# A change to a kernel

A Trainium2 kernel in raw Bass. Each change is traced through the code before it is run; then its result is given, and at the end why.

## The inputs

From the reference program:

~~~python
kernel_name = 'mk_gnn_resnorm_d1_gnn_r32_ecaa13'
_drawn_inputs = setup_inputs
def setup_inputs(seed: int=0):
    np.random.seed(seed)
    _w = jnp.asarray
    def _rec_inputs():
        import jax
        import jax.numpy as jnp
        _gk = jax.random.key(seed)
        x = -7.329e-05 + 0.9999 * jax.random.normal(jax.random.fold_in(_gk, 1), (50000, 512), jnp.float32)
        _s = jax.random.randint(jax.random.fold_in(_gk, 2), (12500,), 0, 50000, jnp.int32)
        _d = jax.random.randint(jax.random.fold_in(_gk, 3), (12500,), 0, 50000, jnp.int32)
        _loop = jnp.arange(50000, dtype=jnp.int32)
        src = jnp.concatenate([_s, _d, _loop])
        dst = jnp.concatenate([_d, _s, _loop])
        _o = jnp.argsort(dst, stable=True)
        src = src[_o]
        dst = dst[_o]
        return (x, src, dst)
    x, src, dst = _rec_inputs()
    def _L0_gnn_setup():
        import jax, jax.numpy as jnp
        import numpy as np
        N = 3125
        E = 25000
        D_IN = 512
        D_OUT = 512
        EPS = 1e-05
        key = jax.random.key(seed)
        k = jax.random.split(key, 7)
        x = jax.random.normal(k[0], (N, D_IN), dtype=jnp.float32)
        edge_index = jax.random.randint(k[1], (2, E), 0, N, dtype=jnp.int64)
        W_l = jax.random.normal(k[2], (D_OUT, D_IN), dtype=jnp.float32) * 0.02
        b_l = jnp.zeros((D_OUT,), dtype=jnp.float32)
        W_r = jax.random.normal(k[3], (D_OUT, D_IN), dtype=jnp.float32) * 0.02
        gamma = jnp.ones((D_OUT,), dtype=jnp.float32)
        beta = jnp.zeros((D_OUT,), dtype=jnp.float32)
        return {'x': x, 'edge_index': edge_index, 'W_l': W_l, 'b_l': b_l, 'W_r': W_r, 'gamma': gamma, 'beta': beta}
    _L0_gnn_all = _L0_gnn_setup()
    _L0_gnn_in = {k: v for k, v in _L0_gnn_all.items() if k in ('W_l', 'b_l', 'W_r', 'gamma', 'beta')}
    del _L0_gnn_all
    return {'x': x, 'src': src, 'dst': dst, 'L0_gnn_W_l': _L0_gnn_in['W_l'], 'L0_gnn_b_l': _L0_gnn_in['b_l'], 'L0_gnn_W_r': _L0_gnn_in['W_r'], 'L0_gnn_gamma': _L0_gnn_in['gamma'], 'L0_gnn_beta': _L0_gnn_in['beta']}
def setup_inputs(seed=0):
    import zlib
    import numpy as np
    out = dict(_drawn_inputs(seed))
    spreads = {'L0_gnn_b_l': (0.0, 0.1), 'L0_gnn_gamma': (1.0, 0.2), 'L0_gnn_beta': (0.0, 0.1)}
    factors = {}
    for name, (base, spread) in spreads.items():
        noise = np.random.default_rng([zlib.crc32(name.encode()), seed]).standard_normal(out[name].shape)
        drawn = base * np.exp(spread * noise) if base else spread * noise
        out[name] = jnp.asarray(drawn.astype(out[name].dtype))
    for name, factor in factors.items():
        out[name] = (out[name] * factor).astype(out[name].dtype)
    return out
~~~

## The kernel

This version passes the check below. Parts that the changes do not touch are left out, as marked.

~~~python
from contextlib import ExitStack
import concourse.bass as bass
from concourse import mybir
ALU = mybir.AluOpType
ACT = mybir.ActivationFunctionType
AX = mybir.AxisListType
F32 = mybir.dt.float32
F32R = mybir.dt.float32r
BF16 = mybir.dt.bfloat16
I32 = mybir.dt.int32
U32 = mybir.dt.uint32
P = 128
TG = 5
GR = TG * P
PW = 2 * P
WIN = 10
HW = (6, 7)
HOTS = sum(HW)
H1 = WIN - HW[1]
FRONT = 8
EARLY = 2
BEHIND = 1
REACH = 3
LAG = 3
EMPTY = 1 << 16
EPS = 1e-5
NB2 = 9
def largest_divisor(n, most):
    return max(k for k in range(1, most + 1) if n % k == 0)
def kernel_body(
    nc, x, xT_whole, xT_part, src, dst, wT_l, b_l, wT_r, gamma, beta, out
):
    N, D = x.shape
    E = src.shape[0]
    KC = D // P
    G = N // GR
    LAST = N - G * GR
    U = G
    TILES = -(-N // P)
    LAST_ROWS = N - (TILES - 1) * P
    EB = largest_divisor(E, P)
    NB = E // EB
    BP = largest_divisor(NB, P)
    BC = NB // BP
    HALF = WIN // 2 * U
    assert D == KC * P and KC * P == 512 and 0 < LAST <= P and N + 2 * P < EMPTY and HALF <= 512
    assert G % 2 == 0 and (G - FRONT) % 2 == 0 and WIN * EB >= PW and G > FRONT + 8 and NB2 < G - 2
    CW = D + 8
    sum_dram = nc.dram_tensor("sum_scratch", (N, CW), F32).ap()
    mean_dram = nc.dram_tensor("mean_scratch", (N, D), F32).ap()
    h_dram = nc.dram_tensor("h_scratch", (N + 2 * P, D), F32).ap()
    def rows_in(g):
        return LAST if isinstance(g, int) and g == G else P
    def tiles_in(g):
        return 1 if isinstance(g, int) and g == G else TG
    def group_of(t, g):
        if isinstance(g, int) and g == G:
            return t[G * GR:N, :]
        return t[bass.ds(g * GR, GR), :].rearrange("(p t) f -> p t f", t=TG)
    def part_of(tile, g):
        return tile[0:LAST, 0, :] if isinstance(g, int) and g == G else tile
    def stored(g):
        return 8 * (g - g % 2) + 16
    with ExitStack() as ctx:
        def sem(name):
            return ctx.enter_context(nc.semaphore(name))
        def allocator(stack, side="left"):
            return lambda name, shape, dt: stack.enter_context(nc.sbuf_tensor(name, shape, dt, side=side))
        def ps(name):
            return ctx.enter_context(nc.psum_tensor(name, [P, 512], F32))
# ... lines 71 to 103 left out
        si = s1("si", [P, 4, 2], U32)
        wgt = s1("wgt", [P, 4, 2], F32)
        ndeg = s1("ndeg", [P, 4, 2], F32)
        zero = ExitStack()
# ... lines 108 to 116 left out
        before = s0("before", [BP, BC, U], BF16)
# ... lines 118 to 141 left out
        right = ExitStack()
        sr = allocator(right, "right")
        acc1 = sr("acc1", [P, TG, D], F32)
        acc2 = sr("acc2", [P, TG, D], F32)
        hs = sr("hs", [P, 2, TG, D], F32)
        dT_hi = [sr(f"dT_hi{h}", [P, KC, P], F32R) for h in range(2)]
        dT_lo = [sr(f"dT_lo{h}", [P, KC, P], F32R) for h in range(2)]
        general = ExitStack()
        sg = allocator(general, "right")
        e_src = sg("e_src", [P, 1], U32)
        e_dst = sg("e_dst", [P, 1], U32)
        e_row = sg("e_row", [P, P], U32)
        e_dst_f = sg("e_dst_f", [P, 1], F32)
        e_row_f = sg("e_row_f", [P, P], F32)
        iota_0 = sg("iota_0", [P, P], F32)
        part_g = sg("part_g", [P, 1], F32)
        same = sg("same", [P, P], F32)
        earlier = sg("earlier", [P, P], F32)
        repeated = sg("repeated", [P, 1], F32)
        e_write = sg("e_write", [P, 1], U32)
        e_x = sg("e_x", [P, CW], F32)
        e_sum = sg("e_sum", [P, CW], F32)
        e_count = sg("e_count", [P, 1], F32)
        general.close()
        xn = sr("xn", [P, 2, D], F32)
        xf = sr("xf", [P, 2, 2, D], F32)
        xe = sr("xe", [P, D], F32)
        xe_hi = sr("xe_hi", [P, D], F32R)
        xe_lo = sr("xe_lo", [P, D], F32R)
        dd = sr("dd", [P, 2, D], F32)
        zz = sr("zz", [P, 2, D], F32)
        spread = sr("spread", [P, PW], F32R)
        hot = sr("hot", [P, HOTS, P], BF16)
        hotx = sr("hotx", [P, WIN, P], BF16)
        right.close()
        one.close()
        s2 = allocator(ctx)
        EARLY2, KEPT = 2, 6
        hx = s2("hx", [P, NB2, 2, TG, D], F32)
        places = (0, 1, 3, 4, 5, 6, 2, 7, 8)
        hb = [hx[:, i, 0] for i in places]
        xb = [hx[:, i, 1] for i in places]
        bn = [hb[NB2 - 1][:, i, :] for i in range(5)]
        sum2 = s2("sum2", [P, 4, 8], F32)
        ssq2 = s2("ssq2", [P, 4, 8], F32)
        nm2 = s2("nm2", [P, 4, 8], F32)
        sd2 = s2("sd2", [P, 4, 8], F32)
        rs2 = s2("rs2", [P, 4, 8], F32)
        nr2 = s2("nr2", [P, 4, 8], F32)
        pd = [ps("pd0"), ps("pd1")]
        pe_, px, pz, psl, p6, p7 = (ps(n) for n in ("pe", "px", "pz", "psl", "p6", "p7"))
        banks = [(pe_, px), (pz, psl), (p6, p7)]
        spread_to, turned = (pe_, p6), (px, p7)
        turn = [pe_, px, pz, psl, *pd]
        inverse = [p7[:, 8 * r:8 * r + 8] for r in range(4)]
        s_wl_in, s_wr_in, s_src, s_dst, s_vec = (sem(n) for n in (
            "wl_loaded", "wr_loaded", "src_loaded", "dst_loaded", "vec_loaded"))
        s_pad, s_const, s_pool0 = sem("padding_set"), sem("constants_ready"), sem("pool_step")
        s_wc, s_wch, s_wcl, s_wlh, s_wll = (sem(n) for n in ("wc_summed", "wc_hi", "wc_lo", "wl_hi", "wl_lo"))
        s_pv, s_gv = sem("vector_step"), sem("general_vector_step")
        s_tot, s_base, s_before, s_first, s_pick = (sem(n) for n in (
            "blocks_counted", "blocks_summed", "blocks_before", "first_blocks", "picks_ready"))
        s_cast, s_parts, s_win, s_got = (sem(n) for n in ("parts_cast", "parts_ready", "windows_picked", "windows_copied"))
        s_slot0, s_rank, s_member, s_xrank = (sem(n) for n in (
            "slots_marked", "slots_ranked", "extras_marked", "extras_ranked"))
        s_cov, s_covs, s_flag, s_clear = (sem(n) for n in (
            "edges_covered", "cover_summed", "left_over_ready", "sums_cleared"))
        s_xt = [sem(f"xT_loaded{b}") for b in range(2)]
        s_xh, s_xlp, s_xld = sem("x_hi_ready"), sem("x_lo_by_pool"), sem("x_lo_by_vector")
        s_dm, s_ev = sem("h_summed"), sem("h_copied")
        s_st = [sem(f"h_stored{b}") for b in range(2)]
        s_hot, s_slot, s_ct, s_idx, s_wgt = (sem(n) for n in (
            "one_hots_built", "slots_filled", "slots_copied", "indices_ready", "weights_ready"))
        s_is = sem("index_steps")
        s_gn = [sem(f"rows_gathered{h}") for h in range(2)]
        s_gf = [sem(f"neighbours_gathered{h}") for h in range(2)]
        s_ge = sem("extras_gathered")
        s_go = sem("gather_allowed")
        s_t, s_xeh, s_xel, s_spread = (sem(n) for n in (
            "differences_begun", "extras_hi", "extras_lo", "spread_ready"))
        s_e, s_d, s_x, s_dh, s_dl, s_z, s_ze = (sem(n) for n in (
            "extras_spread", "differences_ready", "differences_transposed", "dT_hi_ready", "dT_lo_ready",
            "z_summed", "z_copied"))
        s_sc = [sem(f"z_added{h}") for h in range(2)]
        s_sl = [sem(f"h_loaded{b}") for b in range(2)]
        s_sl_end = [sem(f"h_end_loaded{i}") for i in range(3)]
        s_a1, s_sq, s_a2 = sem("sums_taken"), sem("squares_ready"), sem("squares_taken")
        s_fz, s_fzd = sem("dump_cleared"), sem("dump_set")
        s_zero, s_zf, s_blk, s_sle, s_eq, s_er, s_sg, s_ss, s_sp, s_sa, s_scg = (sem(n) for n in (
            "zeros_ready", "general_sums_cleared", "block_free", "edges_loaded", "same_row_steps", "repeats_found",
            "sources_gathered", "sums_gathered", "block_summed", "sums_added", "sums_scattered"))
        s_ml, s_mc, s_mm, s_ms, s_mnext = (sem(n) for n in (
            "sums_loaded", "mean_steps", "means_ready", "means_stored", "means_written"))
        s_c = [sem(f"general_{n}") for n in ("loaded", "difference", "transposed", "hi", "lo", "product", "added",
                                             "stored", "squared", "taken")]
        s_done, s_bs, s_b1, s_b2, s_bnr = (sem(n) for n in (
            "phase_one_done", "columns_summed", "bn_vector", "bn_scalar", "bn_ready"))
        s_h2 = [sem(f"h2_loaded{i}") for i in range(NB2)]
        s_h2e = sem("h2_end_loaded")
        s_x2 = [sem(f"x2_loaded{i}") for i in range(NB2)]
        s_os = [sem(f"out_stored{i}") for i in range(NB2)]
        s_mul, s_add, s_y, s_nm, s_q2, s_sd, s_rs, s_oa, s_od, s_on = (sem(n) for n in (
            "scaled", "shifted", "y_ready", "mean_ready", "squares2_ready", "deviation_ready", "offset_ready",
            "normalised_by_act", "inverse_ready", "normalised_by_dve"))
        block = ctx.enter_context(nc.Block())
        def lo_by_dve(g):
            return KC * g - KC * FRONT + 1
        def turns():
            return range(-EARLY, G + LAG + 1)
        later = [(g, t) for g in range(FRONT, G + 1) for t in range(tiles_in(g))]
        def tiles_by(u):
            if u < 0:
                return TG * (u + EARLY + 1)
            return min(len(later), TG * EARLY - (TG * EARLY - len(later)) * (u + 1) // (U - REACH))
        def tiles_at(u):
            return later[tiles_by(u - 1):tiles_by(u)]
        def lows(u, places):
            return lambda place: [g + 1 for i, (later_by, at) in enumerate(places) if at == place
                                  for n, (g, t) in enumerate(tiles_at(u - later_by)) if n == i and t == 2 and g < G]
        def pair_at(u):
            return u if 0 <= u < U else None
        def sums_of(g):
            return h_out[:, g % 2] if isinstance(g, int) and G - 2 <= g < G else hs[:, g % 2]
        def read_back(g):
            return s_sl_end[g - G + 2] if isinstance(g, int) and g >= G - 2 else s_sl[g % 2]
        def sums_at(u):
            return u - LAG if 0 <= u - LAG <= G else None
        def fine(k):
            return k < 1 or k >= G - 1
        def pieces(k):
            return ((0, 2), (2, TG)) if k == G - 1 else ((0, tiles_in(k)),)
        def scales(k):
            return [(t, t + 1) for t in range(tiles_in(k))] if k < 2 or fine(k) else [(0, tiles_in(k))]
        def scaled(k, t):
            return sum(len(scales(j)) for j in range(k)) + 1 + [a <= t < b for a, b in scales(k)].index(True)
        def means(k, t):
            return sum(tiles_in(j) if fine(j) else 1 for j in range(k)) + 1 + (t if fine(k) else 0)
        def by_vector(k):
            return k in (G - 2, G)
        def by_act(k):
            return sum(tiles_in(j) for j in range(k + 1) if not by_vector(j))
        def piece_of(t, k, a, b):
            return group_of(t, k)[:, a:b, :] if k < G else group_of(t, k)
        def piece(tile, k, a, b):
            return tile[:, a:b, :] if k < G else part_of(tile, k)
        @block.sync
        def _(sp):
            def load_xT(g):
                b = g % 2 if isinstance(g, int) else None
                sp.dma_start(raw[:, b, :, 0:LAST] if g == G else raw[:, b],
                             xT_part if g == G else xT_whole[g]).then_inc(s_xt[b], 16)
            load_xT(0)
            for s, w, m in ((s_wl_in, wT_l, 0), (s_wr_in, wT_r, 1)):
                sp.dma_start(w_raw[:, m], w.rearrange("(c p) f -> p c f", p=P)).then_inc(s, 16)
            load_xT(1)
            with nc.allow_non_contiguous_dma(reason="three short vectors, to each partition"):
                for m, v in enumerate((b_l, gamma, beta)):
                    sp.dma_start(vec_b[:, m], v.rearrange("(o f) -> o f", o=1).to_broadcast([P, D])).then_inc(s_vec, 16)
            sp.wait_ge(s_fz, 1)
            for h in range(2):
                sp.dma_start(h_dram[N + h * P:N + h * P + P, :], scale_b[:]).then_inc(s_fzd, 16)
            def after_group(g, b):
                if not isinstance(g, int) or g + 2 <= G:
                    sp.wait_ge(s_dm, TG * g + TG)
                    if isinstance(g, int) and g + 2 == G:
                        sp.dma_start(raw[:, b, :, 0:LAST], xT_part).then_inc(s_xt[b], 16)
                    else:
                        sp.dma_start(raw[:, b], xT_whole[g + 2]).then_inc(s_xt[b], 16)
                sp.wait_ge(s_ev, TG * g + tiles_in(g))
                sp.dma_start(group_of(h_dram, g), part_of(h_out[:, b], g)).then_inc(s_st[b], 16)
            for g in range(FRONT):
                after_group(g, g % 2)
            def load_sums(g):
                b = g % 2
                sp.wait_ge(s_st[b], stored(g))
                last = min(g + BEHIND, U - 1)
                for h in range(2):
                    sp.wait_ge(s_sc[h], 16 * (last + 1))
                if G - 2 <= g < G:
                    sp.wait_ge(s_st[0], stored(G))
                    sp.wait_ge(s_st[1], stored(G - 1))
                elif g >= 2:
                    sp.wait_ge(s_a2, g - 1 if g < G else G - 3)
                sp.dma_start(part_of(sums_of(g), g), group_of(h_dram, g)).then_inc(read_back(g), 16)
            def load2_h(k):
                i = k % NB2
                if k >= NB2:
                    sp.wait_ge(s_os[i], 16 * (k // NB2))
                for a, b in pieces(k):
                    sp.dma_start(piece(hb[i], k, a, b), piece_of(h_dram, k, a, b)).then_inc(s_h2[i] if a == 0 else s_h2e, 16)
            def load2_x(k):
                i = k % NB2
                sp.dma_start(part_of(xb[i], k), group_of(x, k)).then_inc(s_x2[i], 16)
            def load2(first, end):
                for k in range(first, end):
                    load2_h(k)
                    load2_x(k)
            sp.wait_ge(s_flag, 1)
            with sp.If(sp.value_load(left_over[0:1, 0:1], min_val=0, max_val=1) > 0):
                with sp.Fori(0, (G - FRONT) // 2 - 1) as q:
                    for b in range(2):
                        after_group(2 * q + (FRONT + b), b)
                for g in range(G - 2, G + 1):
                    after_group(g, g % 2)
# ... lines 346 to 360 left out
                def mean_tile(d, n):
                    rows = bass.ds(d * P, n)
                    sp.dma_start(e_sum[0:n, :], sum_dram[rows, :]).then_inc(s_ml, 16)
                    sp.wait_ge(s_mm, d + 1)
                    sp.dma_start(mean_dram[rows, :], e_x[0:n, 0:D]).then_inc(s_ms, 16)
                    sp.wait_ge(s_ms, 16 * d + 16)
                    sp.sem_inc(s_mnext, 1)
# ... lines 368 to 373 left out
                def correct(g):
                    sp.dma_start(part_of(hs[:, 0], g), group_of(mean_dram, g)).then_inc(s_c[0], 16)
                    sp.dma_start(part_of(hs[:, 1], g), group_of(x, g)).then_inc(s_c[0], 16)
                    sp.dma_start(part_of(h_out[:, 0], g), group_of(h_dram, g)).then_inc(s_c[0], 16)
                    sp.wait_ge(s_c[6], TG * g + tiles_in(g))
                    sp.dma_start(group_of(h_dram, g), part_of(h_out[:, 0], g)).then_inc(s_c[7], 16)
                    sp.wait_ge(s_c[7], 16 * g + 16)
                    sp.sem_inc(s_mnext, 1)
# ... lines 382 to 388 left out
            with sp.Else():
                for u in turns():
                    for g, t in tiles_at(u):
                        if t == tiles_in(g) - 1:
                            after_group(g, g % 2)
                    if sums_at(u + 1) is not None:
                        load_sums(sums_at(u + 1))
                    if u == U - 1:
# ... lines 397 to 408 left out
            def store2(k):
                i = k % NB2
                for a, b in pieces(k):
                    if by_vector(k):
                        sp.wait_ge(s_on, 1 + (k == G) * TG + b - 1)
                    else:
                        sp.wait_ge(s_oa, by_act(k) - tiles_in(k) + b)
                    sp.dma_start(piece_of(out, k, a, b), piece(hb[i], k, a, b)).then_inc(s_os[i], 16)
# ... lines 417 to 422 left out
            for i in range(NB2):
                sp.wait_ge(s_os[i], 16 * sum(len(pieces(k)) for k in range(i, G + 1, NB2)))
        @block.tensor
        def _(pe):
# ... lines 427 to 447 left out
            def sum_blocks():
                pe.wait_ge(s_const, 2)
                pe.wait_ge(s_tot, 1)
                pe.matmul(psl[0:BP, 0:BC], tri[0:BP, 0:BP], tot_b[:], start=True, stop=False)
                for s in range(1, BC):
                    last = pe.matmul(psl[0:BP, s:BC], ones_b[0:BP, 0:BP], tot_b[:, 0:BC - s], start=False, stop=s == BC - 1)
                last.then_inc(s_base, 1)
            def find_first():
                pe.wait_ge(s_before, 1)
                for c in range(BC):
                    last = pe.matmul(p6[:, 0:U], ones_b[0:BP, :], before[:, c, :], start=c == 0, stop=c == BC - 1)
                last.then_inc(s_first, 1)
# ... lines 460 to 473 left out
            def half(t, j):
                return t[0:EB, j * WIN // 2:(j + 1) * WIN // 2, :].rearrange("p w u -> p (w u)")
            def rank_slots():
                pe.wait_ge(s_slot0, 1)
                pe.wait_ge(s_got, 14)
                for j in range(2):
                    last = pe.matmul(banks[0][j][0:EB, 0:HALF], tri[0:EB, 0:EB], half(b2["slot"], j), start=True, stop=True)
                last.then_inc(s_rank, 1)
            def rank_extras():
                pe.wait_ge(s_member, 1)
                for j in range(2):
                    pe.matmul(banks[1][j][0:EB, 0:HALF], tri[0:EB, 0:EB], half(b2["member"], j), start=True, stop=False)
                    last = pe.matmul(banks[1][j][0:EB, 0:HALF], ones_b[0:EB, 0:EB], half(b2["sofar"], j),
                                     start=False, stop=True)
                last.then_inc(s_xrank, 1)
            def sum_cover():
                pe.wait_ge(s_cov, 1)
                pe.matmul(p6[0:1, 0:1], cov[0:EB, 0:1], ones_ff[0:EB, 0:1], start=True, stop=False)
                pe.matmul(p6[0:1, 0:1], qs[0:BP, :], ones_ff[0:BP, 0:1], start=False, stop=True).then_inc(s_covs, 1)
# ... lines 493 to 505 left out
            def fill_slots(u):
                pe.wait_ge(s_hot, u + 1)
                pe.wait_ge(s_ct, u + 1)
                for h in range(2):
                    for i in range(HW[h]):
                        pe.matmul(psl[:, 8 * h:8 * h + 6], hot[0:EB, HW[0] * h + i, :], vals[0:EB, i + H1 * h, u, :],
                                  start=i == 0, stop=i == HW[h] - 1)
                for w in range(WIN):
                    last = pe.matmul(psl[:, 16:20], hotx[0:EB, w, :], valsx[0:EB, w, u, :], start=w == 0, stop=w == WIN - 1)
                last.then_inc(s_slot, 1)
            def spread_extras(u, h):
                if h == 0:
                    pe.wait_ge(s_xel, u + 1)
                    pe.wait_ge(s_spread, u + 1)
                if u > 0:
                    pe.wait_ge(s_d, 2 * u + h - 1)
                to = spread[:, h * P:(h + 1) * P]
                pe.matmul(spread_to[h][:], to, xe_hi[:], start=True, stop=False)
                pe.matmul(spread_to[h][:], to, xe_lo[:], start=False, stop=True).then_inc(s_e, 1)
            def transpose_difference(u, h):
                pe.wait_ge(s_d, 2 * u + h + 1)
                if u > 0:
                    pe.wait_ge(s_dl, 2 * u + h - 1)
                for kc in range(KC):
                    last = pe.transpose(turned[h][:, kc * P:(kc + 1) * P], dd[:, h, kc * P:(kc + 1) * P], ident[:])
                last.then_inc(s_x, 1)
            def times_wl(out_bank, n, h=0):
                for kc in range(KC):
                    hi, lo = dT_hi[h][:, kc, 0:n], dT_lo[h][:, kc, 0:n]
                    pe.matmul(out_bank[0:n, :], hi, wl["hi"][:, kc, :], start=kc == 0, stop=False)
                    pe.matmul(out_bank[0:n, :], hi, wl["lo"][:, kc, :], start=False, stop=False)
                    last = pe.matmul(out_bank[0:n, :], lo, wl["hi"][:, kc, :], start=False, stop=kc == KC - 1)
                return last
            def correction(u, h):
                if 2 * u + h == 0:
                    pe.wait_ge(s_wll, KC)
                pe.wait_ge(s_dl, 2 * u + h + 1)
                if 2 * u + h > 0:
                    pe.wait_ge(s_ze, 2 * u + h)
                times_wl(pz, P, h).then_inc(s_z, 1)
            def sum_columns(m, acc, tiles):
                for t in tiles:
                    last = pe.matmul(pd[m][:], ones_ff[:], acc[:, t, :], start=t == 1, stop=t == 0)
                return last
            pe.wait_ge(s_flag, 1)
            with pe.If(pe.value_load(left_over[0:1, 0:1], min_val=0, max_val=1) > 0):
# ... lines 552 to 562 left out
                def correct(g, t):
# ... lines 564 to 572 left out
                    if t > 0 or not isinstance(g, int):
                        pe.wait_ge(s_c[6], TG * g + t)
                    times_wl(pz, n).then_inc(s_c[5], 1)
                pe.wait_ge(s_wll, KC)
                with pe.Fori(0, G) as g:
# ... lines 578 to 585 left out
            with pe.Else():
                for u in turns():
                    a, tiles = pair_at(u), tiles_at(u)
                    def plain(i):
                        for g, t in tiles[i:i + 1]:
                            product(g, g % 2, t)
                    if a is not None:
                        spread_extras(a, 0)
                    plain(0)
                    if a is not None:
                        spread_extras(a, 1)
                    plain(1)
                    if a is not None:
                        transpose_difference(a, 0)
                    plain(2)
                    if a is not None:
                        transpose_difference(a, 1)
                    if len(tiles) == TG:
                        plain(3)
                    if a is not None:
                        correction(a, 0)
                    plain(3 if len(tiles) < TG else 4)
                    if u + 2 < U:
                        fill_slots(u + 2)
                    if a is not None:
                        correction(a, 1)
                pe.wait_ge(s_a1, G)
# ... lines 613 to 620 left out
        def _(act):
            def x_high(g, b, kc):
                n = LAST if isinstance(g, int) and g == G else GR
                if kc == 0:
                    act.wait_ge(s_xt[b], 8 * (g - b) + 16)
                    if not isinstance(g, int) or g >= 2:
                        act.wait_ge(s_dm, TG * g - TG)
                act.activation(x_hi[:, b, kc, 0:n], raw[:, b, kc, 0:n], ACT.Copy).then_inc(s_xh, 1)
            def copy_h(g, b, t):
                n = rows_in(g)
                act.wait_ge(s_dm, TG * g + t + 1)
                if t == 0 and (not isinstance(g, int) or g >= 2):
                    act.wait_ge(s_st[b], 8 * (g - b))
                act.activation(h_out[0:n, b, t, :], pd[(b + t) % 2][0:n, :], ACT.Copy).then_inc(s_ev, 1)
            def copy_window(a):
                if a == 0:
                    act.wait_ge(s_cast, 1)
                act.wait_ge(s_win, 2 * a + 2)
                for j in range(2):
                    act.activation(got[0:EB, a, j * WIN // 2:(j + 1) * WIN // 2, :].rearrange("p w u -> p (w u)"),
                                   banks[a % 3][j][0:EB, 0:HALF], ACT.Copy).then_inc(s_got, 1)
            act.dma_start(src_i[:, :, 0:EB], src.rearrange("(c b p) -> b c p", b=BP, p=EB)).then_inc(s_src, 16)
            wide, block = EB + 2, BP * EB
            def blocks(first, pattern):
                return bass.AP(dst.tensor, first * EB - 1, [*pattern, [1, wide]])
# ... lines 646 to 653 left out
            for kc in range(KC):
                act.wait_ge(s_wc, kc + 1)
                act.activation(wc["hi"][:, kc, :], w_raw[:, 1, kc, :], ACT.Copy).then_inc(s_wch, 1)
            for kc in range(KC):
                x_high(1, 1, kc)
            between = {(2, 3): range(7)}
            for g in range(FRONT):
                for t in range(TG):
                    copy_h(g, g % 2, t)
                    if g >= 1 and t < KC:
                        x_high(g + 1, (g + 1) % 2, t)
                    if g == 0 and t < KC:
                        act.activation(wl["hi"][:, t, :], w_raw[:, 0, t, :], ACT.Copy).then_inc(s_wlh, 1)
                    for a in between.get((g, t), ()):
                        copy_window(a)
            def extras_high(u):
                act.wait_ge(s_ge, 16 * u + 16)
                if u > 0:
                    act.wait_ge(s_e, 2 * u)
                act.activation(xe_hi[:], xe[:], ACT.Copy).then_inc(s_xeh, 1)
            def difference_high(u, h):
                act.wait_ge(s_x, 2 * u + h + 1)
                if u > 0:
                    act.wait_ge(s_z, 2 * u + h - 1)
                act.activation(dT_hi[h][:].rearrange("p c r -> p (c r)"), turned[h][:], ACT.Copy).then_inc(s_dh, 1)
            def copy_z(u, h):
                act.wait_ge(s_z, 2 * u + h + 1)
                act.wait_ge(s_wgt, u + 1)
                if u > 0:
                    act.wait_ge(s_sc[h], 16 * u)
                act.activation(zz[:, h, :], pz[:], ACT.Copy, scale=wgt[:, u % 4, h:h + 1]).then_inc(s_ze, 1)
            def square(g, t):
                n = rows_in(g)
                if t == 0:
                    act.wait_ge(s_a1, g + 1)
                act.activation(sums_of(g)[0:n, t, :], sums_of(g)[0:n, t, :], ACT.Square).then_inc(s_sq, 1)
            act.wait_ge(s_flag, 1)
            with act.If(act.value_load(left_over[0:1, 0:1], min_val=0, max_val=1) > 0):
                with act.Fori(0, (G - FRONT) // 2 - 1) as q:
                    for b in range(2):
                        for t in range(TG):
                            copy_h(2 * q + (FRONT + b), b, t)
                            if t < KC:
                                x_high(2 * q + (FRONT + b + 1), 1 - b, t)
                for g in range(G - 2, G + 1):
                    for t in range(tiles_in(g)):
                        copy_h(g, g % 2, t)
                        if t < KC and g < G:
                            x_high(g + 1, (g + 1) % 2, t)
                def correct(g):
                    for t in range(tiles_in(g)):
                        n = rows_in(g)
                        act.wait_ge(s_c[2], TG * g + t + 1)
                        if t > 0 or not isinstance(g, int):
                            act.wait_ge(s_c[5], TG * g + t)
                        act.activation(dT_hi[0][:, :, 0:n], px[:].rearrange("p (c r) -> p c r", c=KC)[:, :, 0:n],
                                       ACT.Copy).then_inc(s_c[3], 1)
                    act.wait_ge(s_c[6], TG * g + tiles_in(g))
                    act.activation(part_of(hs[:, 1], g), part_of(h_out[:, 0], g), ACT.Square).then_inc(s_c[8], 1)
# ... lines 713 to 715 left out
            with act.Else():
                for u in turns():
                    a, s, sp_ = pair_at(u), sums_at(u), sums_at(u - 1)
                    tiles = tiles_at(u)
                    def plain(ts):
                        for g, t in ts:
                            copy_h(g, g % 2, t)
                            if t in (1, 2) and g < G:
                                for kc in (2 * t - 2, 2 * t - 1):
                                    x_high(g + 1, (g + 1) % 2, kc)
                    if pair_at(u - 1) is not None:
                        copy_z(u - 1, 1)
                    if sp_ is not None:
                        for t in range(3, tiles_in(sp_)):
                            square(sp_, t)
                    plain(tiles[0:2])
                    if a is not None:
                        difference_high(a, 0)
                    plain(tiles[2:3])
                    if a is not None:
                        difference_high(a, 1)
                    plain(tiles[3:4])
                    if pair_at(u + 1) is not None:
                        extras_high(u + 1)
                    if a is not None:
                        copy_z(a, 0)
                    plain(tiles[4:])
                    if s is not None:
                        for t in range(min(3, tiles_in(s))):
                            square(s, t)
            act.wait_ge(s_bs, 1)
            act.activation(bn[1], pd[0][:], ACT.Square, scale=1.0 / N).then_inc(s_b2, 1)
            act.wait_ge(s_b1, 2)
            act.activation(bn[3], bn[2], ACT.Sqrt, bias=eps_c[:]).then_inc(s_b2, 1)
            def means2(k, a, b):
                n, r = rows_in(k), k % 4
                act.wait_ge(s_y, TG * k + b)
                act.activation(nm2[0:n, r, a:b], sum2[0:n, r, a:b], ACT.Copy, scale=-1.0 / D).then_inc(s_nm, 1)
            def squares2(k):
                i, n = k % NB2, rows_in(k)
# ... lines 756 to 764 left out
                act.activation(sd2[0:n, k % 4, 0:tiles_in(k)], ssq2[0:n, k % 4, 0:tiles_in(k)], ACT.Sqrt,
                               bias=eps_c[0:n], scale=1.0 / D).then_inc(s_sd, 1)
            def normalise(k):
                i, n = k % NB2, rows_in(k)
                act.wait_ge(s_rs, k + 1)
                for t in range(tiles_in(k)):
                    act.activation(hb[i][0:n, t, :], xb[i][0:n, t, :], ACT.Identity, bias=nr2[0:n, k % 4, t:t + 1],
                                   scale=rs2[0:n, k % 4, t:t + 1]).then_inc(s_oa, 1)
            for k in range(G + 2):
                if k <= G:
# ... lines 775 to 780 left out
        def _(dve):
            steps = {s_pv: 0, s_gv: 0, s_is: 0}
            def link(ins, s=s_pv):
                steps[s] += 1
                ins.then_inc(s, 1)
                dve.wait_ge(s, steps[s])
# ... lines 787 to 795 left out
            def low_weights(kc):
                dve.wait_ge(s_wch, kc + 1)
                dve.tensor_tensor(wc["lo"][:, kc, :], w_raw[:, 1, kc, :], wc["hi"][:, kc, :].bitcast(F32),
                                  ALU.subtract).then_inc(s_wcl, 1)
# ... lines 800 to 850 left out
            def each(t):
                return t[a].unsqueeze(1).to_broadcast([EB, WIN, U])
# ... lines 853 to 865 left out
            link(dve.tensor_scalar(vc, va, -float(GR * BEHIND), None, ALU.is_ge))
            link(dve.scalar_tensor_tensor(vc, va, float(GR * REACH), vc, ALU.is_lt, ALU.mult))
            link(dve.tensor_tensor(va, active, loop, ALU.add))
            dve.tensor_tensor(vc, va, vc, ALU.mult)
# ... lines 870 to 902 left out
                                                b2["member"][a, lot].rearrange("p w u -> p (w u)"), ALU.add, ALU.mult)
            link(last)
            dve.tensor_copy(xr[a].rearrange("p u w -> p w u"), vb)
            link(dve.tensor_reduce(cov[a, 1:2], vb, AX.XY, ALU.max))
            link(dve.tensor_scalar(cov[a, 1:2], cov[a, 1:2], float(P), None, ALU.is_gt))
            dve.tensor_tensor(cov[a, 0:1], cov[a, 0:1], cov[a, 1:2], ALU.subtract).then_inc(s_cov, 1)
            dve.wait_ge(s_covs, 1)
            link(dve.tensor_scalar(left_f[0:1, :], p6[0:1, 0:1], -1.0, float(E + N), ALU.mult, ALU.add))
            dve.tensor_scalar(left_over[0:1, :], left_f[0:1, :], 0.5, None, ALU.is_gt).then_inc(s_flag, 1)
            dve.memset(psl[:], 0.0).then_inc(s_ct, 1)
            def x_low(g, b, kc):
                n = LAST if isinstance(g, int) and g == G else GR
                dve.wait_ge(s_xh, KC * g + kc + 1)
                dve.tensor_tensor(x_lo[:, b, kc, 0:n], raw[:, b, kc, 0:n], x_hi[:, b, kc, 0:n].bitcast(F32),
                                  ALU.subtract).then_inc(s_xld, 1)
            def one_hots(u):
                if u > 0:
                    dve.wait_ge(s_slot, u)
                dve.tensor_tensor(hot[a], iota_b[a].unsqueeze(1).to_broadcast([EB, HOTS, P]),
                                  rel[a, u].unsqueeze(2).to_broadcast([EB, HOTS, P]), ALU.is_equal)
                dve.tensor_tensor(hotx[a], iota1_b[a].unsqueeze(1).to_broadcast([EB, WIN, P]),
                                  xr[a, u].unsqueeze(2).to_broadcast([EB, WIN, P]), ALU.is_equal).then_inc(s_hot, 1)
            def indices(u):
                k = u % 4
                if u >= 4:
                    for h in range(2):
                        dve.wait_ge(s_sc[h], 16 * (u - 3))
                dve.wait_ge(s_slot, u + 1)
                dve.tensor_copy(ct[:, k, :], psl[:, 0:24]).then_inc(s_ct, 1)
                dve.wait_ge(s_ct, u + 2)
                view = ct[:, k, :].rearrange("p (a b) -> p a b", b=8)
                dve.scalar_tensor_tensor(idxf[:], view[:, :, 0:2], 256.0, view[:, :, 2:4], ALU.mult, ALU.add)
                dve.tensor_scalar(ndeg[:, k, :], view[:, 0:2, 4], -1.0, None, ALU.mult)
                link(dve.tensor_tensor(cnt[:], view[:, 0:2, 4], view[:, 0:2, 5], ALU.add), s_is)
                dve.tensor_scalar(gi[:, k, :], idxf[:].rearrange("p a b -> p (a b)"), float(EMPTY), None, ALU.add)
                dve.scalar_tensor_tensor(si[:, k, :], idxf[:, 0:2, 0], float(EMPTY), dump[:], ALU.add, ALU.min).then_inc(s_idx, 1)
                link(dve.tensor_scalar(cmax[:], cnt[:], 1.0, None, ALU.max), s_is)
                link(dve.reciprocal(inv[:], cmax[:]), s_is)
                dve.scalar_tensor_tensor(wgt[:, k, :], cnt[:], 1.0, inv[:], ALU.min, ALU.mult).then_inc(s_wgt, 1)
            def begin(u, h):
                dve.wait_ge(s_gn[h], 16 * u + 16)
                dve.wait_ge(s_gf[h], 16 * u + 16)
                dve.wait_ge(s_wgt, u + 1)
                b = u % 2
                dve.scalar_tensor_tensor(xf[:, b, h, :], xn[:, h, :], ndeg[:, u % 4, h:h + 1], xf[:, b, h, :],
                                         ALU.mult, ALU.add).then_inc(s_t, 1)
            def extras_low(u):
                dve.wait_ge(s_xeh, u + 1)
                dve.tensor_tensor(xe_lo[:], xe[:], xe_hi[:].bitcast(F32), ALU.subtract).then_inc(s_xel, 1)
                if u > 0:
                    dve.wait_ge(s_e, 2 * u)
                dve.tensor_scalar(spread[:], iota1_f[:], ct[:, u % 4, 17:18], None, ALU.is_equal).then_inc(s_spread, 1)
            def difference(u, h):
                dve.wait_ge(s_e, 2 * u + h + 1)
                dve.wait_ge(s_t, 2 * u + h + 1)
                if u > 0:
                    dve.wait_ge(s_x, 2 * u + h - 1)
                dve.tensor_tensor(dd[:, h, :], spread_to[h][:], xf[:, u % 2, h, :], ALU.add).then_inc(s_d, 1)
            def difference_low(u, h):
                dve.wait_ge(s_dh, 2 * u + h + 1)
                if u > 0:
                    dve.wait_ge(s_z, 2 * u + h - 1)
                dve.tensor_tensor(dT_lo[h][:].rearrange("p c r -> p (c r)"), turned[h][:],
                                  dT_hi[h][:].rearrange("p c r -> p (c r)").bitcast(F32), ALU.subtract).then_inc(s_dl, 1)
            def take_sums(g):
                n, t = rows_in(g), tiles_in(g)
                dve.wait_ge(read_back(g), stored(g) if g < G - 2 else 16)
                dve.wait_ge(s_clear, 1)
                if g > 0:
                    dve.wait_ge(s_a1, g)
                dve.tensor_tensor(acc1[0:n, 0:t], acc1[0:n, 0:t], sums_of(g)[0:n, 0:t], ALU.add).then_inc(s_a1, 1)
            def take_squares(g):
                n, t = rows_in(g), tiles_in(g)
                dve.wait_ge(s_sq, TG * g + t)
                if g > 0:
                    dve.wait_ge(s_a2, g)
                dve.tensor_tensor(acc2[0:n, 0:t], acc2[0:n, 0:t], sums_of(g)[0:n, 0:t], ALU.add).then_inc(s_a2, 1)
            dve.wait_ge(s_flag, 1)
            with dve.If(dve.value_load(left_over[0:1, 0:1], min_val=0, max_val=1) > 0):
# ... lines 982 to 1008 left out
                def mean_tile(d, n):
                    dve.wait_ge(s_ml, 16 * d + 16)
                    dve.tensor_scalar(e_count[0:n], e_sum[0:n, D:D + 1], 1.0, None, ALU.max).then_inc(s_mc, 1)
                    dve.wait_ge(s_mc, 2 * d + 1)
                    dve.reciprocal(e_count[0:n], e_count[0:n]).then_inc(s_mc, 1)
                    dve.wait_ge(s_mc, 2 * d + 2)
                    dve.tensor_scalar(e_x[0:n, 0:D], e_sum[0:n, 0:D], e_count[0:n], None, ALU.mult).then_inc(s_mm, 1)
# ... lines 1016 to 1018 left out
                def correct(g):
# ... lines 1020 to 1023 left out
                    for t in range(tiles):
# ... lines 1025 to 1027 left out
                        dve.wait_ge(s_c[5], TG * g + t + 1)
                        dve.tensor_tensor(h_out[0:m, 0, t, :], pz[0:m, :], h_out[0:m, 0, t, :], ALU.add).then_inc(s_c[6], 1)
                    dve.wait_ge(s_c[6], TG * g + tiles)
                    dve.tensor_tensor(acc1[0:m, 0:tiles], acc1[0:m, 0:tiles], h_out[0:m, 0, 0:tiles], ALU.add)
# ... lines 1032 to 1038 left out
            with dve.Else():
                for u in turns():
                    p = pair_at(u)
                    low = lows(u, ((0, 1), (0, 2), (0, 3), (0, 4), (1, 0)))
                    def x_lows(place):
                        for g in low(place):
                            for kc in range(KC):
                                x_low(g, g % 2, kc)
                    if p is not None:
                        difference(p, 0)
                    x_lows(0)
                    if 0 <= u + 2 < U:
                        one_hots(u + 2)
                    if p is not None:
                        difference(p, 1)
                    x_lows(1)
                    if u < U and sums_at(u - 1) is not None:
                        take_squares(sums_at(u - 1))
                    if p is not None:
                        difference_low(p, 0)
                    x_lows(2)
                    if p is not None:
                        difference_low(p, 1)
                    x_lows(3)
                    if sums_at(u) is not None:
                        take_sums(sums_at(u))
                    if u >= U:
                        take_squares(sums_at(u - 1))
                    if pair_at(u + 1) is not None:
                        extras_low(u + 1)
                        begin(u + 1, 0)
# ... lines 1070 to 1091 left out
            def shift(k, t):
                i, n, m = k % NB2, rows_in(k), TG * k + t
                dve.wait_ge(s_mul, scaled(k, t))
                if m >= len(turn):
                    dve.wait_ge(s_y, m - len(turn) + 1)
                dve.tensor_tensor(turn[m % len(turn)][0:n, :], hb[i][0:n, t, :], p6[0:n, :], ALU.add).then_inc(s_add, 1)
            def sum_y(k, t):
                i, n, m = k % NB2, rows_in(k), TG * k + t
                dve.wait_ge(s_add, m + 1)
                dve.scalar_tensor_tensor(xb[i][0:n, t, :], turn[m % len(turn)][0:n, :], 0.0, xb[i][0:n, t, :],
                                         ALU.max, ALU.add, accum_out=sum2[0:n, k % 4, t:t + 1]).then_inc(s_y, 1)
            def invert(k):
                n, r, t = rows_in(k), k % 4, tiles_in(k)
                dve.wait_ge(s_sd, k + 1)
                dve.reciprocal(inverse[r][0:n, 0:t], sd2[0:n, r, 0:t]).then_inc(s_od, 1)
                dve.reciprocal(rs2[0:n, r, 0:t], sd2[0:n, r, 0:t])
                dve.wait_ge(s_od, k + 1)
                dve.tensor_tensor(nr2[0:n, r, 0:t], nm2[0:n, r, 0:t], inverse[r][0:n, 0:t], ALU.mult).then_inc(s_rs, 1)
            def normalise(k):
                i, n = k % NB2, rows_in(k)
                dve.wait_ge(s_rs, k + 1)
                for t in range(tiles_in(k)):
                    dve.tensor_scalar(hb[i][0:n, t, :], xb[i][0:n, t, :], nm2[0:n, k % 4, t:t + 1], rs2[0:n, k % 4, t:t + 1],
                                      ALU.add, ALU.mult).then_inc(s_on, 1)
# ... lines 1116 to 1134 left out
        def _(pool):
            def number(t, pattern, base, channel):
                return pool.iota(t, pattern, base=base, channel_multiplier=channel, allow_small_or_imprecise_dtypes=True)
# ... lines 1138 to 1154 left out
            def x_low(g, b, kc):
                n = LAST if isinstance(g, int) and g == G else GR
                pool.wait_ge(s_xh, KC * g + kc + 1)
                pool.tensor_tensor(x_lo[:, b, kc, 0:n], raw[:, b, kc, 0:n],
                                   x_hi[:, b, kc, 0:n].bitcast(F32), ALU.subtract).then_inc(s_xlp, 1)
# ... lines 1160 to 1174 left out
            def indexed(out, table, of, index, scatter=False):
                by = bass.IndirectOffsetOnAxis(ap=index, axis=0)
                return pool.indirect_dma_start(out=table if scatter else out, out_offset=by if scatter else None,
                                               in_=out if scatter else table, in_offset=None if scatter else by,
                                               bounds_check=of - 1, oob_is_err=False)
            with pool.If(left > 0):
# ... lines 1181 to 1188 left out
                    indexed(e_sum[0:EB, :], sum_dram[:, :], N, e_dst[0:EB, :]).then_inc(s_ss, 16)
                    pool.wait_ge(s_sa, n + 1)
                    pool.sem_inc(s_go, 1)
                    indexed(e_sum[0:EB, :], sum_dram[:, :], N, e_write[0:EB, :], scatter=True).then_inc(s_scg, 16)
                    pool.wait_ge(s_scg, 16 * n + 16)
                    pool.sem_inc(s_blk, 1)
            with pool.Else():
                pool.memset(xn[:], 0.0)
                pool.memset(xf[:], 0.0)
                pool.memset(xe[:], 0.0).then_inc(s_clear, 1)
                pool.wait_ge(s_clear, 2)
                def gather(u, h):
                    k, b = u % 4, u % 2
                    if h == 0:
                        pool.wait_ge(s_idx, u + 1)
                        if u >= 1:
                            pool.wait_ge(s_xel, u)
                        indexed(xe[:], x[:, :], N, gi[:, k, 4:5]).then_inc(s_ge, 16)
                    if u >= 1:
                        pool.wait_ge(s_t, 2 * u - 1 + h)
                    if u >= 2:
                        pool.wait_ge(s_d, 2 * u - 3 + h)
                    indexed(xn[:, h, :], x[:, :], N, gi[:, k, 2 * h:2 * h + 1]).then_inc(s_gn[h], 16)
                    indexed(xf[:, b, h, :], x[:, :], N, gi[:, k, 2 * h + 1:2 * h + 2]).then_inc(s_gf[h], 16)
                def add_z(u, h):
                    pool.wait_ge(s_ze, 2 * u + h + 1)
                    if u == 0 and h == 0:
                        pool.wait_ge(s_fzd, 32)
                    if h == 0:
                        for g in (u + REACH - 2, u + REACH - 1):
                            g = min(g, G if g % 2 == G % 2 else G - 1)
                            pool.wait_ge(s_st[g % 2], stored(g))
                    by = bass.IndirectOffsetOnAxis(ap=si[:, u % 4, h:h + 1], axis=0)
                    pool.indirect_dma_start(out=h_dram[:, :], out_offset=by, in_=zz[:, h, :], in_offset=None,
                                            bounds_check=N + 2 * P - 1, oob_is_err=True,
                                            compute_op=ALU.add).then_inc(s_sc[h], 16)
                for u in turns():
                    p = pair_at(u)
                    if pair_at(u - 1) is not None:
                        add_z(u - 1, 1)
                    if pair_at(u + 1) is not None:
                        gather(u + 1, 0)
                    if pair_at(u + 1) is not None:
                        gather(u + 1, 1)
                    if p is not None:
                        add_z(p, 0)
            pool.wait_ge(s_bnr, 1)
            for k in range(G + 1):
                i, n = k % NB2, rows_in(k)
                for j, (a, b) in enumerate(scales(k)):
                    pool.wait_ge(s_h2[i], 16 * (k // NB2) + 16)
                    if any(0 < p[0] < b for p in pieces(k)):
                        pool.wait_ge(s_h2e, 16)
                    pool.tensor_tensor(hb[i][0:n, a:b], hb[i][0:n, a:b],
                                       scale_b[0:n].unsqueeze(1).to_broadcast([n, b - a, D]), ALU.mult).then_inc(s_mul, 1)
def kernel(**inputs):
    import numpy as np
    import concourse.bacc as bacc
    from concourse.bass_utils import run_bass_kernel_spmd
    x = inputs["x"]
    n, d = x.shape
    whole = n // GR * GR
    arrays = {
        "x": x,
        "xT_whole": x[:whole].reshape(n // GR, P, TG, d // P, P).transpose(0, 4, 3, 2, 1),
        "xT_part": x[whole:].reshape(n - whole, d // P, P).transpose(2, 1, 0),
        "src": inputs["src"],
        "dst": inputs["dst"],
        "wT_l": inputs["L0_gnn_W_l"].T,
        "b_l": inputs["L0_gnn_b_l"],
# ... lines 1259 to 1265 left out
    args = [nc.dram_tensor(name, a.shape, mybir.dt.from_np(a.dtype), kind="ExternalInput").ap()
            for name, a in arrays.items()]
    out = nc.dram_tensor("out", x.shape, F32, kind="ExternalOutput").ap()
# ... lines 1269 to 1271 left out
~~~

## The check

Each version is built for the chip and then run in the instruction-level simulator with its race detector on. The run must end, and the outputs must be finite and agree with the reference within bounds. A version can fail by a data race, a semaphore race, a deadlock, NaN or inf, wrong values, a read of memory that it has not written, or a refusal by the build. The simulator fills memory that was never written with NaN and refuses most reads of bytes that still belong to an earlier tile.

## Change 1, to the kernel above

~~~diff
--- before.py
+++ after.py
@@ -22,6 +22,7 @@
 BEHIND = 1
 REACH = 3
 LAG = 3
+HELD = 4
 EMPTY = 1 << 16
 EPS = 1e-5
 NB2 = 9
@@ -169,7 +170,7 @@
         xe_hi = sr("xe_hi", [P, D], F32R)
         xe_lo = sr("xe_lo", [P, D], F32R)
         dd = sr("dd", [P, 2, D], F32)
-        zz = sr("zz", [P, 2, D], F32)
+        zz = sr("zz", [P, 2, 2, D], F32)
         spread = sr("spread", [P, PW], F32R)
         hot = sr("hot", [P, HOTS, P], BF16)
         hotx = sr("hotx", [P, WIN, P], BF16)
@@ -222,7 +223,7 @@
         s_e, s_d, s_x, s_dh, s_dl, s_z, s_ze = (sem(n) for n in (
             "extras_spread", "differences_ready", "differences_transposed", "dT_hi_ready", "dT_lo_ready",
             "z_summed", "z_copied"))
-        s_sc = [sem(f"z_added{h}") for h in range(2)]
+        s_sc = [[sem(f"z_added{h}_{b}") for b in range(2)] for h in range(2)]
         s_sl = [sem(f"h_loaded{b}") for b in range(2)]
         s_sl_end = [sem(f"h_end_loaded{i}") for i in range(3)]
         s_a1, s_sq, s_a2 = sem("sums_taken"), sem("squares_ready"), sem("squares_taken")
@@ -252,7 +253,9 @@
         def tiles_by(u):
             if u < 0:
                 return TG * (u + EARLY + 1)
-            return min(len(later), TG * EARLY - (TG * EARLY - len(later)) * (u + 1) // (U - REACH))
+            if u >= U - REACH:
+                return len(later)
+            return TG * EARLY + (len(later) - HELD - TG * EARLY) * (u + 1) // (U - REACH)
         def tiles_at(u):
             return later[tiles_by(u - 1):tiles_by(u)]
         def lows(u, places):
@@ -316,7 +319,8 @@
                 sp.wait_ge(s_st[b], stored(g))
                 last = min(g + BEHIND, U - 1)
                 for h in range(2):
-                    sp.wait_ge(s_sc[h], 16 * (last + 1))
+                    for v in (last - 1, last):
+                        sp.wait_ge(s_sc[h][v % 2], 16 * (v // 2) + 16)
                 if G - 2 <= g < G:
                     sp.wait_ge(s_st[0], stored(G))
                     sp.wait_ge(s_st[1], stored(G - 1))
@@ -679,9 +683,9 @@
             def copy_z(u, h):
                 act.wait_ge(s_z, 2 * u + h + 1)
                 act.wait_ge(s_wgt, u + 1)
-                if u > 0:
-                    act.wait_ge(s_sc[h], 16 * u)
-                act.activation(zz[:, h, :], pz[:], ACT.Copy, scale=wgt[:, u % 4, h:h + 1]).then_inc(s_ze, 1)
+                if u > 1:
+                    act.wait_ge(s_sc[h][u % 2], 16 * (u // 2))
+                act.activation(zz[:, u % 2, h, :], pz[:], ACT.Copy, scale=wgt[:, u % 4, h:h + 1]).then_inc(s_ze, 1)
             def square(g, t):
                 n = rows_in(g)
                 if t == 0:
@@ -926,7 +930,7 @@
                 k = u % 4
                 if u >= 4:
                     for h in range(2):
-                        dve.wait_ge(s_sc[h], 16 * (u - 3))
+                        dve.wait_ge(s_sc[h][u % 2], 16 * (u // 2) - 16)
                 dve.wait_ge(s_slot, u + 1)
                 dve.tensor_copy(ct[:, k, :], psl[:, 0:24]).then_inc(s_ct, 1)
                 dve.wait_ge(s_ct, u + 2)
@@ -1219,17 +1223,16 @@
                             g = min(g, G if g % 2 == G % 2 else G - 1)
                             pool.wait_ge(s_st[g % 2], stored(g))
                     by = bass.IndirectOffsetOnAxis(ap=si[:, u % 4, h:h + 1], axis=0)
-                    pool.indirect_dma_start(out=h_dram[:, :], out_offset=by, in_=zz[:, h, :], in_offset=None,
+                    pool.indirect_dma_start(out=h_dram[:, :], out_offset=by, in_=zz[:, u % 2, h, :], in_offset=None,
                                             bounds_check=N + 2 * P - 1, oob_is_err=True,
-                                            compute_op=ALU.add).then_inc(s_sc[h], 16)
+                                            compute_op=ALU.add).then_inc(s_sc[h][u % 2], 16)
                 for u in turns():
                     p = pair_at(u)
+                    if pair_at(u + 1) is not None:
+                        gather(u + 1, 0)
+                        gather(u + 1, 1)
                     if pair_at(u - 1) is not None:
                         add_z(u - 1, 1)
-                    if pair_at(u + 1) is not None:
-                        gather(u + 1, 0)
-                    if pair_at(u + 1) is not None:
-                        gather(u + 1, 1)
                     if p is not None:
                         add_z(p, 0)
             pool.wait_ge(s_bnr, 1)
~~~

### Trace

1. The hunks, in order.
- `HELD = 4` is a new constant.
- `zz` grows from `[P, 2, D]` to `[P, 2, 2, D]` F32, which is 4096 more bytes per partition.
- `s_sc` goes from two semaphores to four, indexed `[h][parity of u]`.
- `tiles_by` gets a new schedule that leaves tiles for turn `U - REACH`.
- `load_sums` waits on two pairs, `last - 1` and `last`.
- `copy_z` waits from `u > 1` on its own parity and writes `zz[:, u % 2, h, :]`.
- `indices` waits on the parity semaphore.
- `add_z` reads the new `zz` slice and increments `s_sc[h][u%2]`.
- The Pool turn issues both gathers before `add_z(u - 1, 1)`.

2. Sizes. N = 50000, GR = 640, G = U = 78 and LAST = 80. `later` has 70*5 + 1 = 351 tiles.

3. Space and semaphores. The left-side allocations are partly left out, so the phase-one total cannot be formed. Phase two does not contain `zz`. The printed semaphores come to about 151 with the two new ones. The Trainium skill's overview gives 256 per NeuronCore, of which some are reserved; the count likely still closes.

4. `tiles_by`. For u < 0 it gives 5 and 10. Then it is 10 + 337*(u+1)//75.
- u = 0 gives 14, u = 37 gives 180, u = 73 gives 342, u = 74 gives 347 and u = 75 gives 351.
- No turn has more than five tiles.
- Turn 75 holds indices 347..350, which are group 77 tiles 2, 3, 4 and group 78 tile 0.
- `lows` finds t == 2 at i = 0, place 0, so `x_low(78)` runs in DVE turn 75. ACT raises its last `s_xh` in `plain(tiles[0:2])` of turn 75. PE uses it at `plain(3)`, after `correction(75, 0)`.
- Neither needs a later step of the other. The body of `product` is left out, but its call order stays g, t ascending.

5. Do the stores reach the adds in time? `add_z(u, 0)` needs groups u+1 and u+2 stored.
- u = 71 needs 330 tiles and has 333. u = 72 needs 335 and has 338. u = 73 needs 340 and has 342. u = 74 needs 345 and has 347. u = 75 needs 350 and has 351.
- SP runs `after_group` before `load_sums` in a turn, so the store does not sit behind the add that awaits it. This closes.

6. Semaphore arithmetic.
- Increments for parity b come from pairs b, b+2 and so on. `copy_z(u)` waits 16*(u//2), which is every same-parity add up to u-2. For u = 2 it is 16 (add 0), for u = 3 it is 16 (add 1), and for u = 77 it is 608 (add 75). So `zz[:, u%2, h]` is free when it is written.
- Can two DMAs share one count in flight? `add_z(u+2, h)` waits on `s_ze` from `copy_z(u+2, h)`, which waited for add u. So they cannot.
- `indices(u)` waits 16*(u//2) - 16. At u = 4 this is 16 (add 0), and at u = 77 it is 592 (add 73, the 37th odd add). This protects `si` and `wgt` slot u%4.
- `load_sums(0)` has last = 1 and waits 16 on both. `load_sums(76)` waits for pairs 76 and 77, 624 on each. No semaphore race appears.

7. Does the Pool order deadlock? `gather(u+1, h)` needs `s_xel >= u+1`, `s_t >= 2u+1+h`, `s_d >= 2u-1+h` and `s_idx >= u+2`.
- The first three come from DVE turn u-1 or earlier. Its `take_sums(u-4)` needs `load_sums(u-4)`, which waits for add u-3.
- `fill_slots(u+1)` on PE turn u-1 follows `correction(u-1, 0)`. That needs `copy_z(u-2, 1)`, which waits for add u-4.
- All those adds precede the gather on Pool. The only add moved behind is (u-1, 1), which SP first needs in its turn-u load. The printed lines show no cycle. The call of `indices` is left out.

8. Which destinations does `add_z` name? `si[:, k, :]` is `min(idxf + EMPTY, dump)`. An empty slot therefore goes to its entry of `dump`, a constant with one value per partition and half. `h_dram` has `N + 2 * P` rows, room for two halves of 128 dump rows. Nothing in `dump[:]` depends on u. So an empty slot (p, h) of pair u and the same empty slot of pair u+1 accumulate into the same DRAM row.

9. What ordered these before? `copy_z(u, h)` waited `s_sc[h] >= 16 * u`, so add (u-1, h) had landed before add (u, h) could issue. The two halves could overlap, and the table has room for a separate dump row per half. Now `act.wait_ge(s_sc[h][u % 2], 16 * (u // 2))` reaches only add u-2.

10. Does another path order add (u, h) after add (u-1, h)?
- `s_wgt` leads to `indices(u)`, which waits for add u-4.
- For add (77, 1), the ACT steps of turn 77 include `square(74, ...)`. This leads back to `load_sums(74)`, whose last is 75. So add 75 is ordered and add 76 is not.
- `add_z(77, 0)` waits for stores 78 and 77, issued in SP turn 75. The load before them, in turn 74, waited for add 73.
- `load_sums(75)` waits for add 76. Its consumer `take_sums(75)` is in DVE turn 78, after everything `copy_z(77, 1)` needs.
- Between `add_z(76, 1)` and `add_z(77, 1)` the Pool queue gives issue order only. The Trainium skill's page on DMA states that two DMAs through one engine are not ordered, and that an accumulating DMA beside another access to the same bytes needs a wait on the earlier semaphore. No path orders add (77, 1) after add (76, 1).

11. Do two neighbouring pairs really have equal empty slots? 25000 random endpoints hit about 50000*(1 - e^-0.5) = 19674 distinct rows, spread about 52. There are 78*256 = 19968 slots.
- If ranks fill pairs in order, 76 pairs take 19456 and pair 76 takes about 218. Slots 90..127 of its half 1 are then empty, and pair 77 is wholly empty.
- Rows N + 128 + p, for the empty p, are then hit by add (76, 1) and add (77, 1).
- If slots are filled otherwise, roughly 294 empties lie elsewhere. The slot assignment is partly left out (`pick_windows`), so the exact collision depends on it. A draw above 19712 would fill pair 76 and remove this one.

12. Real rows. If each active row has one slot, adds of different pairs touch distinct real rows. The dump rows are never loaded: `load_sums` and `load2_h` read `group_of(h_dram, g)`, inside N. So the overlap would not alter an output. It is a fault of ordering and not of values.

13. Weighing. The buffer, the counts, the schedule and the Pool reordering all close. What stays open is the overlap of neighbouring pairs' adds on the shared dump rows, most likely for pairs 76 and 77. No wait separates two read-modify-writes of the same DRAM bytes. The forecast is a data race reported on `h_scratch`. The doubt is whether an empty slot repeats in neighbouring pairs for the drawn input.

Verdict before the run: it fails with a data race (chance of passing: 36 in 100).

### Result

The version failed with a data race.

~~~text
RaceCondition: Single-core race (core 0)
READ(h_scratch) without proper synchronization with prior op WRITE(h_scratch) that updates z_added1_0 to 624, but this READ only waited on z_added1_0 >= 608. Both are SDMA packets (numbered per (queue, engine) ring, over the whole run, in the order their producers registered them): prior is packet #543 on SWDGE queue 0 (qPoolDynamic) engine 15; current is packet #545 on SWDGE queue 0 (qPoolDynamic) engine 15: same ring (engine 15), but no packet from #543 up to (not including) #545 carries DMB, and a bit on the later packet itself orders nothing before it. Remedy: DMB on the earlier packet (or [cut]
Prior Instruction I-27942 :  PL DMACopy out=[dt.float32@h_scratch_set:[[512, 50256], [1, 512]]] in=[dt.float32@zz_set+512:[[2048, 128], [1, 512]], dt.uint32@si_set+1:[[8, 128], [1, 1]], R[Pool_val_50255_27940]] queue=qPoolDynamic mode=Copy oob_is_err=True cce_op=AluOpType.add single_packet=False ant_dge_precooked=False  update:S[z_added1_0]+=16
Current Instruction I-27952 :  PL DMACopy out=[dt.float32@h_scratch_set:[[512, 50256], [1, 512]]] in=[dt.float32@zz_set+1536:[[2048, 128], [1, 512]], dt.uint32@si_set+3:[[8, 128], [1, 1]], R[Pool_val_50255_27950]] queue=qPoolDynamic mode=Copy oob_is_err=True cce_op=AluOpType.add single_packet=False ant_dge_precooked=False  update:S[z_added1_1]+=16
~~~

## Trying a fix

Steps 8 to 11 found this. `zz_set+512` and `si_set+1` are half 1 of pair 76, whose add raises `z_added1_0` to 624; `zz_set+1536` and `si_set+3` are half 1 of pair 77, ordered only after 608, the add of pair 74. The remedy text is cut.

~~~diff
--- before.py
+++ after.py
@@ -1223,4 +1223,6 @@
                             g = min(g, G if g % 2 == G % 2 else G - 1)
                             pool.wait_ge(s_st[g % 2], stored(g))
+                    if u > 0:
+                        pool.wait_ge(s_sc[h][(u - 1) % 2], 16 * ((u - 1) // 2) + 16)
                     by = bass.IndirectOffsetOnAxis(ap=si[:, u % 4, h:h + 1], axis=0)
                     pool.indirect_dma_start(out=h_dram[:, :], out_offset=by, in_=zz[:, u % 2, h, :], in_offset=None,
~~~

For pair 77 the new wait asks for 624 on the even semaphore, so the add of pair 76 has landed. Each awaited add was issued earlier on Pool and needs nothing later, so no cycle arises. Both halves are covered, while the doubled `zz` and the early gathers stay. The open risk is a hidden fault: the larger `zz` moves `spread`, `hot` and `hotx` by 4096 bytes, and the early phase-two loads into `hx` are partly left out. Chance of passing: 77 in 100.

The patched version passed the check.

The run confirms that the new wait closes the reported race and that the larger `zz` fails nothing in the check; the patched version was not run on a chip. It cures the fault with a completion wait. It gives up the overlap of one half's adds in neighbouring pairs, and Pool's later gathers wait behind it. The failed run, without the new wait, reported no add before `add_z(77, 1)`, the last one. Separate dump rows per parity might also do, if only those rows overlap.

## Why change 1 failed

The rule that decides is that an accumulating DMA reads its destination and writes it later, so a second access to the same bytes must be ordered after the first one's completion, as by a wait on its completion semaphore. Issue from one queue is not enough; the Trainium skill's DMA page says both. Before the change `act.wait_ge(s_sc[h], 16 * u)` in `copy_z` supplied that wait.

The shared bytes are likely the dump rows. On a chip (not run) a lost addition there would change no output, since the printed loads of `h_dram` stay within N and empty slots carry weight 0.

The trace in hindsight. The forecast was right. Steps 8 to 10 decided it.

Two side statements are false. Step 3: "about 151 with the two new ones"; the printed semaphores come to 147 with them. Step 4: "at i = 0, place 0"; `lows` is called with `(0, 1)` first, so a tile at n = 0 goes to place 1, after `difference(p, 1)`. Turn 75 and the absence of a cycle stand.

Step 8 guessed the contents of `dump`, and step 11 the filling of slots in rank order; neither definition is printed. The first result settles that half 1 of pairs 76 and 77 overlaps in `h_scratch`, without naming the row. The patched version passed, which bears out that the missing order was the fault and that the rest of the change holds under the check.

To carry over. When a buffer and its semaphore are split by parity, check what else the old full-count wait ordered: here it also kept successive accumulating DMAs into one DRAM tensor apart, where empty slots of neighbouring pairs can share a dump row.
